# A change to a kernel

A Trainium2 kernel in raw Bass. Each change is traced through the code before it is run; then its result is given, and at the end why.

## The inputs

From the reference program:

~~~python
kernel_name = 'mk_conv_preact_d1_conv_nchw256_54c41c'
_drawn_inputs = setup_inputs
def setup_inputs(seed: int = 0):
    np.random.seed(seed)
    _w = jnp.asarray
    def _rec_inputs():
        import jax
        import jax.numpy as jnp
        _gk = jax.random.key(seed)
        x = -0.0003957 + 1 * jax.random.normal(jax.random.fold_in(_gk, 1), (64, 256, 28, 28), jnp.float32)
        return x
    x = _rec_inputs()
    def _L0_conv_setup():
        import jax, jax.numpy as jnp
        import numpy as np
        from jax import lax
        K = 8
        SCALE = 100.0
        @jax.custom_vjp
        def bin_w(x):
            return jnp.sign(x)
        def _bin_w_fwd(x):
            return (jnp.sign(x), None)
        def _bin_w_bwd(_, g):
            return (g,)
        bin_w.defvjp(_bin_w_fwd, _bin_w_bwd)
        @jax.custom_vjp
        def bin_a(x):
            return jnp.sign(x)
        def _bin_a_fwd(x):
            return (jnp.sign(x), x)
        def _bin_a_bwd(x, g):
            return (g * jnp.clip(2.0 - jnp.abs(2.0 * x), 0.0, None),)
        bin_a.defvjp(_bin_a_fwd, _bin_a_bwd)
        @jax.custom_vjp
        def sdp(m, z, rv):
            return (rv @ z)[0] + m
        def _sdp_fwd(m, z, rv):
            return ((rv @ z)[0] + m, rv)
        def _sdp_bwd(rv, g):
            grad_m = g
            grad_z = rv.T @ g[None, :] * np.sqrt(SCALE)
            return (grad_m, grad_z, jnp.zeros_like(rv))
        sdp.defvjp(_sdp_fwd, _sdp_bwd)
        def _forward(x, M, Z, alpha, rv):
            N = M.size
            m = M.reshape(N)
            z = Z.reshape(K, N)
            A = m * m + jnp.sum(z * z, axis=0) / SCALE
            inv = lax.rsqrt(A)
            m_used = m + lax.stop_gradient(m * inv - m)
            z_used = z + lax.stop_gradient(z * inv - z)
            w = sdp(m_used, z_used, rv)
            bw = bin_w(w).reshape(M.shape)
            ba = bin_a(x)
            out = lax.conv_general_dilated(ba, bw, window_strides=(1, 1), padding=((1, 1), (1, 1)), dimension_numbers=('NCHW', 'OIHW', 'NCHW'))
            return out * alpha
        key = jax.random.key(seed)
        k1, k2, k3, k4, k5 = jax.random.split(key, 5)
        x = jax.random.normal(k1, (64, 256, 28, 28), dtype=jnp.float32)
        M = jax.random.normal(k2, (256, 256, 3, 3), dtype=jnp.float32)
        Z = jax.random.normal(k3, (8, 256, 256, 3, 3), dtype=jnp.float32)
        alpha = jax.random.uniform(k4, (256, 1, 1), dtype=jnp.float32)
        rv = jax.random.normal(k5, (1, 8), dtype=jnp.float32) * np.float32(1.0 / np.sqrt(SCALE))
        return {'x': x, 'M': M, 'Z': Z, 'alpha': alpha, 'rv': rv}
    _L0_conv_all = _L0_conv_setup()
    _L0_conv_in = {k: v for k, v in _L0_conv_all.items() if k in ('M', 'Z', 'alpha', 'rv', )}
    del _L0_conv_all
    return {
        "x": x,
        "L0_conv_M": _L0_conv_in["M"],
        "L0_conv_Z": _L0_conv_in["Z"],
        "L0_conv_alpha": _L0_conv_in["alpha"],
        "L0_conv_rv": _L0_conv_in["rv"],
    }
def setup_inputs(seed=0):
    import zlib
    import numpy as np
    out = dict(_drawn_inputs(seed))
    spreads = {}
    factors = {}
    for name, (base, spread) in spreads.items():
        noise = np.random.default_rng([zlib.crc32(name.encode()), seed]).standard_normal(out[name].shape)
        drawn = base * np.exp(spread * noise) if base else spread * noise
        out[name] = jnp.asarray(drawn.astype(out[name].dtype))
    for name, factor in factors.items():
        out[name] = (out[name] * factor).astype(out[name].dtype)
    return out
~~~

## The kernel

This version passes the check below. Parts that the changes do not touch are left out, as marked.

~~~python
from contextlib import ExitStack
import concourse.bass as bass
from concourse import mybir
P = 128
ALU = mybir.AluOpType
ACT = mybir.ActivationFunctionType
BF16 = mybir.dt.bfloat16
F32 = mybir.dt.float32
F32R = mybir.dt.float32r
I32 = mybir.dt.int32
I16 = mybir.dt.int16
U16 = mybir.dt.uint16
# ... lines 13 to 17 left out
TRI = 3
BODY = 4
TOP_ROWS = 17
SPLIT = 14
# ... lines 22 to 31 stand in the diff
    HALVES = C // P
    assert H == W and HALVES == 2 and CO == C and CI == C and KH == 3 and KW == 3
# ... lines 34 to 41 left out
    TILES = TRI + 2
# ... lines 43 to 48 left out
    SLOTS = TRI * BODY
    SIGNS = (H + 2) * PITCH + 2
    TAPS = KH * KW
    CB = 32
    CW = CB * TAPS
    UNITS = HALVES * CI // CB
    LOADS = UNITS // 2
    PARTS = P // CB
    GROUP_UNITS = UNITS // HALVES
# ... lines 58 to 76 stand in the diff
    out_v = out.rearrange("n (h p) a b -> n p h (a b)", p=P)
    z_v = Z.rearrange("(q k) (h j o) i a b -> q h o k j (i a b)", k=KQ, j=KQ, o=QUAD)
    m_v = M.rearrange("o i a b -> o (i a b)")
    alpha_v = alpha.rearrange("(h p) a b -> h p (a b)", p=P)
    with ExitStack() as ctx:
        def sb(name, shape, dt):
            return ctx.enter_context(nc.sbuf_tensor(name, shape, dt))
        def psum(name, shape, dt):
            return ctx.enter_context(nc.psum_tensor(name, shape, dt))
        def sem(name):
            return ctx.enter_context(nc.semaphore(name))
        x_flat = sb("x_sb", [P, X_FLOATS], F32)
# ... lines 89 to 95 stand in the diff
        rv_sb = sb("rv_sb", [P, K], F32)
        alpha_sb = sb("alpha_sb", [P, HALVES], F32)
        ident = sb("ident", [P, 3, P], BF16)
        one = sb("one", [P, P], F32)
        hundredth = sb("hundredth", [P, QUAD], F32)
        select = sb("select", [P, KQ, QUAD], F32)
        mix = sb("mix", [P, K // KQ, QUAD], F32)
        unread = sb("unread", [P, 2, PIX], BF16)
        bn = sb("bn", [P, TRI, 4, 6], F32)
        chan = sb("chan", [P, BODY, BLOCK // 4, 4], F32)
        grp = sb("grp", [P, BODY + TRI, BLOCK // 4, 4], F32)
        by_value = sb("by_value", [P, 2, BLOCK], F32)
# ... lines 108 to 110 left out
        var = sb("var", [P, BODY, TRI, 2], F32)
        var_eps = sb("var_eps", [P, BODY, TRI, 2], F32)
        rstd = sb("rstd", [P, BODY, TRI, 2], F32)
        shift = sb("shift", [P, BODY, TRI, 2], F32)
# ... lines 115 to 122 stand in the diff
        w_sign = low_flat[:, 2 * QR * CW:2 * QR * CW + HALVES * PARTS * CW].bitcast(BF16).rearrange(
# ... lines 124 to 135 stand in the diff
        borders_zero = sem("borders_zero")
        mix_step = sem("mix_step")
        z_squares_done = sem("z_squares_done")
# ... lines 139 to 144 stand in the diff
        w_done = sem("w_done")
        w_sign_done = sem("w_sign_done")
        taps_done = sem("taps_done")
        act_wts_done = sem("act_wts_done")
        dve_wts_done = sem("dve_wts_done")
        act_sums_done = sem("act_sums_done")
        dve_sums_done = sem("dve_sums_done")
        bn_step = sem("bn_step")
        grp_step = sem("grp_step")
        grp_done = sem("grp_done")
        var_step = sem("var_step")
        var_done = sem("var_done")
        rstd_done = sem("rstd_done")
        shift_done = sem("shift_done")
        signs_done = sem("signs_done")
        first_done = sem("first_done")
        rest_done = sem("rest_done")
        part_done = sem("part_done")
        whole_done = sem("whole_done")
# ... lines 164 to 176 stand in the diff
        def bodies(eng, body):
            body(0, BODY, True, False)
# ... lines 179 to 189 left out
        END, ONE = BODY, BODY + 1
        FIRST = tuple(TILES + i for i in range(2 * TRI))
        LAST = tuple((END, b) for b in FIRST) + ((ONE, TILES), (ONE, TILES + 1))
        BEFORE = (TRIPLES - 1) * TRI * HALVES
        def first_tile(k):
            return 0 if isinstance(k, int) and k <= 0 else k * TILES + 1
        LAST_TILE = first_tile(TRIPLES - 1)
        def bank(b):
            return (b + 1) % TILES
# ... lines 199 to 215 left out
        block = ctx.enter_context(nc.Block())
        @block.sync
        def _(sp):
            def load_weights(c):
                b, h = divmod(c, HALVES)
# ... lines 221 to 234 stand in the diff
                sp.dma_start(x_sb[:, slot_of(t, j)], x_v[r * SLOTS + TRI * t + j]).then_inc(x_loaded[slot_of(t, j)], 16)
            def store(r, t, j):
                sp.wait_ge(out_done, (r * SLOTS + TRI * t + j + 1) * HALVES)
# ... lines 238 to 250 stand in the diff
                    store(r, t, 0)
                    store(r, t, 1)
                    if width(t + BODY, last) > 0:
                        load(r, t + BODY, 0, first)
# ... lines 255 to 262 left out
            for j in range(TRI):
                sp.wait_ge(out_done, BEFORE + (j + 1) * HALVES)
                store_rows(END, j, 0, H)
            sp.wait_ge(rows_done, HALVES)
            store_rows(ONE, 0, 0, H // 2)
            sp.wait_ge(out_done, N * HALVES)
            store_rows(ONE, 0, H // 2, H)
            for n in range(SLOTS):
# ... lines 271 to 318 stand in the diff
                for t in range(KW):
                    tap = ROW_ORDER[g] * KW + t
                    o = taps_ps[n][:, t * P:(t + 1) * P]
                    if h == 0:
                        pe.matmul(o, v[:, tap, :], ident[:, 0], start=t == 0, stop=False, skip_group_check=True)
                    else:
                        pe.matmul(o, v[:, tap, :], ident[:, 1], start=False, stop=False, skip_group_check=True)
                        mm = pe.matmul(o, v[:, tap, :], ident[:, 2], start=False, stop=True, skip_group_check=True)
                if h == 1:
                    mm.then_inc(taps_done, 1)
            def pack_early(n):
                pe.wait_ge(w_sign_done, GROUP_UNITS)
                if n == 1:
                    pe.wait_ge(dve_wts_done, 1)
# ... lines 333 to 336 left out
            def products(t, b, at, n0, n1):
                for n in range(n0, n1):
# ... lines 339 to 346 left out
                    mm = pe.matmul(sums_of_tile(b, at, skip, drop), wts[:, ch, kh * KW + kw], e, start=n == 0,
                                   stop=n == PRODUCTS - 1, skip_group_check=True)
                return mm
            def first_products(t, b, at, images, number, begun=0):
                need(pe, low_done, number - TILES + 1)
                if begun < TAPS:
                    pe.wait_ge(signs_done, images * HALVES - 1)
                    products(t, b, at, begun, TAPS)
                pe.wait_ge(signs_done, images * HALVES)
                products(t, b, at, TAPS, SPLIT).then_inc(first_done, 1)
            def rest_products(t, b, at, number):
                pe.wait_ge(part_done, number + 1)
# ... lines 359 to 387 stand in the diff
            for n in range(TAP_ROUNDS, HALVES * TAP_ROUNDS):
                pack(n, 1)
            products(0, FIRST[1], 1, 0, TAPS)
# ... lines 391 to 415 left out
            for i, (t, b) in enumerate(LAST):
                images = N if t == ONE else N - TRI + (b - TILES) // 2
                first_products(t, b, bank(i), images, LAST_TILE + i)
                t, b = LAST[i - 1] if i > 0 else (END - 1, TILES - 1)
                rest_products(t, b, bank(i - 1), LAST_TILE + i - 1)
            rest_products(ONE, TILES + 1, bank(len(LAST) - 1), LAST_TILE + len(LAST) - 1)
        @block.scalar
        def _(act):
# ... lines 424 to 444 stand in the diff
                ch, slot = divmod(b * 2 + c % 2, PARTS)
                nc.scalar.activation(w_sign[:, ch, h, slot * CW:(slot + 1) * CW], w[:, c % QR],
                                     ACT.Sign).then_inc(w_sign_done, 1)
            def copy_taps(n):
                ch, g = divmod(n, TAP_ROUNDS)
                act.wait_ge(taps_done, n + 1)
                nt = TAPS // TAP_ROUNDS
# ... lines 452 to 465 stand in the diff
                                     ACT.Abs_reciprocal_sqrt).then_inc(rstd_done, 1)
            def half_signs(k, g, t, j, h):
                act.wait_ge(shift_done, g + 1)
                need(act, rest_done, first_tile(k - 1))
# ... lines 470 to 474 left out
            def image_signs(k, g, t, j):
                for h in range(HALVES):
                    half_signs(k, g, t, j, h)
            def fraction(b, at, number):
                act.wait_ge(first_done, number + 1)
# ... lines 480 to 548 stand in the diff
            bodies(act, body)
            for i, (t, b) in enumerate(LAST):
                fraction(b, bank(i), LAST_TILE + i)
# ... lines 552 to 556 left out
        def _(pool):
# ... lines 558 to 580 left out
            def variance(g, t, j0, j1, spot=None):
                pool.wait_ge(grp_done, g + 1)
                v = slice(j0, j1)
                spot = t % BODY if spot is None else spot
                mean = grp[:, spot, v, 0:4:2]
                nc.gpsimd.tensor_tensor(mean_sq[:, t % BODY, v], mean, mean, ALU.mult).then_inc(var_step, 1)
# ... lines 587 to 598 left out
        def _(dve):
            dve.wait_ge(consts_loaded, 16 * (1 + HALVES))
            dve.wait_ge(const_step, 1 + KQ)
            for kq in range(K // KQ):
                nc.vector.tensor_scalar(mix[:, kq], select[:, 0], rv_sb[:, kq * KQ:kq * KQ + 1], None,
                                        ALU.mult).then_inc(mix_step, 1)
            for k in range(1, KQ):
                for kq in range(K // KQ):
                    dve.wait_ge(mix_step, (k - 1) * (K // KQ) + kq + 1)
# ... lines 608 to 638 stand in the diff
                dve.wait_ge(taps_done, n + 1)
                nt = TAPS // TAP_ROUNDS
# ... lines 641 to 646 stand in the diff
                    h, a = divmod(q, 2)
                    nc.vector.bn_stats(bn[:, i % TRI, q],
                                       x_sb[:, i, h, a * HALF_PIX:(a + 1) * HALF_PIX]).then_inc(bn_step, 1)
# ... lines 650 to 686 stand in the diff
                nc.vector.reduce_sum(group_sum[:, t % 2], by_value[:, t % 2].rearrange("p (g c) -> p g c", c=CPG),
                                     axis=mybir.AxisListType.X).then_inc(grp_step, 1)
            def group_scale(g, t):
                dve.wait_ge(grp_step, g * 3 + 2)
                nc.vector.tensor_scalar(group_mean[:, t % 2], group_sum[:, t % 2], 1.0 / CPG, None,
                                        ALU.mult).then_inc(grp_step, 1)
            def group_back(g, t, spot=None):
                spot = t % BODY if spot is None else spot
                dve.wait_ge(grp_step, g * 3 + 3)
                nc.vector.transpose(grp[:, spot].rearrange("p (g c) k -> p g (c k)", c=CPG // 4),
                                    group_mean[:, t % 2].unsqueeze(2).to_broadcast([P, BLOCK // CPG, CPG])
                                    ).then_inc(grp_done, 1)
            def negative_mean(g, t, j0, j1, spot=None):
                spot = t % BODY if spot is None else spot
                dve.wait_ge(rstd_done, g + 1)
                nc.vector.scalar_tensor_tensor(out=shift[:, t % BODY, j0:j1], in0=grp[:, spot, j0:j1, 0:4:2],
                                               scalar=-1.0, in1=rstd[:, t % BODY, j0:j1], op0=ALU.mult,
                                               op1=ALU.mult).then_inc(shift_done, 1)
            def high(v):
                return v.bitcast(I16)[..., 1::2]
            def high_sum(k, t, b, at, number):
# ... lines 708 to 710 left out
                nc.vector.scalar_tensor_tensor(out=image_tile(whole[:, t % 2], b),
                                               in0=flat_tile(conv_ps[at][:, 0:columns(b)], b),
                                               scalar=FRACTION / PACK, in1=flat_tile(fractions, b), op0=ALU.mult,
                                               op1=ALU.add).then_inc(whole_done, 1)
            def low_sum(k, t, b, at, number):
                dve.wait_ge(whole_done, number + 1)
                nc.vector.scalar_tensor_tensor(out=image_tile(low[:, t % 2], b),
                                               in0=image_tile(high(whole[:, t % 2]), b), scalar=-float(PACK),
                                               in1=flat_tile(conv_ps[at][:, 0:columns(b)], b), op0=ALU.mult,
                                               op1=ALU.add).then_inc(low_done, 1)
            def tile_sums(k, t, b, at, number):
                high_sum(k, t, b, at, number)
                low_sum(k, t, b, at, number)
            def outputs(t, j, tiles, done, r0=0, r1=H):
                dve.wait_ge(low_done, tiles)
                for h, v in ((1, high(whole[:, t % 2, j])), (0, low[:, t % 2, j])):
                    v = v.rearrange("p (a b) -> p a b", b=PITCH)[:, r0:r1, 0:W]
                    o = x_sb[:, slot_of(t, j), h].rearrange("p (a b) -> p a b", b=W)[:, r0:r1]
                    ins = nc.vector.scalar_tensor_tensor(out=o, in0=v, scalar=alpha_sb[:, h:h + 1], in1=o, op0=ALU.mult,
# ... lines 730 to 786 stand in the diff
                low_sum(0, 0, FIRST[0], 0, 0)
# ... lines 788 to 794 stand in the diff
                low_sum(0, 0, FIRST[3], 3, 3)
                negative_mean(TRI, 1, 0, TRI)
                for j in range(TRI):
                    sums(0, 2, j, lambda: None)
            def body(r, count, first, last):
                for t in range(count):
                    k = r * BODY + t
                    if first and t == 0:
                        first_triple()
# ... lines 804 to 810 stand in the diff
                        if b == turn + 1:
                            group_back(k + 3, t + 1)
                        if b >= 2 and b - 2 < later and b > 2:
                            sums(r, t + STAT_LEAD, b - 2, lambda: tile_sums(k, t, b - 2, bank(b - 2), start + b - 2))
# ... lines 815 to 823 left out
                        if b == turn:
                            group_add(k + 3, t + 1)
# ... lines 826 to 832 stand in the diff
            tile_sums(TRIPLES - 2, END - 1, TRI, bank(TRI), LAST_TILE - 2)
            group_add(TRIPLES + 2, ONE)
            group_scale(TRIPLES + 2, ONE)
            tile_sums(TRIPLES - 2, END - 1, TRI + 1, bank(TRI + 1), LAST_TILE - 1)
# ... lines 837 to 868 left out
~~~

## The check

Each version is built for the chip and then run in the instruction-level simulator with its race detector on. The run must end, and the outputs must be finite and agree with the reference within bounds. A version can fail by a data race, a semaphore race, a deadlock, NaN or inf, wrong values, a read of memory that it has not written, or a refusal by the build. The simulator fills memory that was never written with NaN and refuses most reads of bytes that still belong to an earlier tile.

## Change 1, to the kernel above

~~~diff
--- before.py
+++ after.py
@@ -22,10 +22,9 @@
 STAT_LEAD = 2
 OWN_SLOTS = 4
 ZR = 3
-SQ = 2
-MQ = 4
+MR = 2
 QR = 4
-ACT_DRAWS = 6
+ACT_DRAWS = 3
 def conv_preact(nc, x, M, Z, alpha, rv, out):
     N, C, H, W = x.shape
     K, CO, CI, KH, KW = Z.shape
@@ -58,19 +57,15 @@
     CPG = C // GROUPS
     BLOCK = 32
     assert BLOCK % CPG == 0 and TRI * 4 <= BLOCK
-    INV_LAG = 2
-    SIGN_LAG = 3
-    BUILD_AT = GROUP_UNITS + SIGN_LAG
+    BUILD_AT = GROUP_UNITS // 2
     TAP_ROUNDS = 3
     QUAD = 32
     ROW_ORDER = (1, 0, 2)
     KQ = P // QUAD
     assert K // KQ == 2 and TAPS == 9
     CONST_STEPS = 2 * 4 + 3 + 1 + 1 + KQ
-    TWIN = UNITS - 2
-    Z_DMAS = 16 * (K // KQ * KQ + 1)
+    DONE_EARLY = UNITS - 2
     PRODUCTS = HALVES * TAPS
-    EARLY = TRI
     Z_FLOATS = ZR * K * 2 * CW
     X_FLOATS = max(SLOTS * HALVES * PIX, OWN_SLOTS * HALVES * PIX + Z_FLOATS)
     x_v = x.rearrange("n (h p) a b -> n p h (a b)", p=P)
@@ -89,7 +84,7 @@
         signs = sb("signs", [P, 2 * TRI, HALVES, SIGNS], F32R)
         wts = sb("wts", [P, HALVES, TAPS, P], F32R)
         m_sb = sb("m_sb", [P, ZR, 2 * CW], F32)
-        m_sq = sb("m_sq", [P, MQ, CW], F32)
+        m_sq = sb("m_sq", [P, MR, 2 * CW], F32)
         part = sb("part", [P, TILES, 512], I32)
         whole = sb("whole", [P, 2, TRI, SPAN], I32)
         low = sb("low", [P, 2, TRI, SPAN], F32)
@@ -115,8 +110,8 @@
         x_sb = x_flat[:, 0:SLOTS * HALVES * PIX].rearrange("p (s h f) -> p s h f", h=HALVES, f=PIX)
         z_sb = x_flat[:, OWN_SLOTS * HALVES * PIX:OWN_SLOTS * HALVES * PIX + Z_FLOATS].rearrange(
             "p (r q j f) -> p r q j f", r=ZR, q=K // KQ, j=KQ)
-        z_sq = whole[:].bitcast(F32).rearrange("p r t f -> p (r t f)")[:, 0:SQ * K * CW].rearrange(
-            "p (r k f) -> p r k f", r=SQ, k=K)
+        z_sq = whole[:].bitcast(F32).rearrange("p r t f -> p (r t f)")[:, 0:2 * K * CW].rearrange(
+            "p (k f) -> p k f", k=K)
         low_flat = low[:].rearrange("p r t f -> p (r t f)")
         inv = low_flat[:, 0:QR * CW].rearrange("p (r f) -> p r f", r=QR)
         w = low_flat[:, QR * CW:2 * QR * CW].rearrange("p (r f) -> p r f", r=QR)
@@ -124,12 +119,11 @@
             "p (c h f) -> p c h f", c=HALVES, h=HALVES)
         conv_ps = [psum(f"conv_ps{i}", [P, 512], F32) for i in range(TILES)]
         wt_ps = [psum(f"wt_ps{i}", [P, 512], F32) for i in range(3)]
-        a_ps = conv_ps[3:5]
-        q_ps = [conv_ps[2], wt_ps[0], wt_ps[1]]
-        taps_ps = [wt_ps[2], wt_ps[2], wt_ps[2], wt_ps[2], wt_ps[0], a_ps[0]]
+        q_ps = [conv_ps[2], conv_ps[3], conv_ps[4], wt_ps[0]]
+        a_ps = wt_ps[1:3]
+        taps_ps = [conv_ps[1], conv_ps[1], conv_ps[1], conv_ps[2], conv_ps[3], wt_ps[1]]
         consts_loaded = sem("consts_loaded")
-        z_loaded = [sem(f"z_loaded{i}") for i in range(ZR)]
-        last_loaded = sem("last_loaded")
+        part_loaded = [[sem(f"part_loaded{p}_{i}") for i in range(ZR)] for p in range(K // KQ)]
         x_loaded = [sem(f"x_loaded{i}") for i in range(SLOTS)]
         stored = [sem(f"stored{i}") for i in range(SLOTS)]
         const_step = sem("const_step")
@@ -139,6 +133,7 @@
         dve_squares_done = sem("dve_squares_done")
         m_squares_done = sem("m_squares_done")
         q_done = sem("q_done")
+        a_first_done = sem("a_first_done")
         a_done = sem("a_done")
         a_full = sem("a_full")
         inv_done = sem("inv_done")
@@ -164,13 +159,13 @@
         low_done = sem("low_done")
         out_done = sem("out_done")
         rows_done = sem("rows_done")
-        def loaded_unit(c):
-            return z_loaded[c // 2 % ZR], Z_DMAS * (c // 2 // ZR + 1)
-        def loaded_part(p):
-            return (last_loaded, 16 * KQ) if p == 1 else (z_loaded[(LOADS - 1) % ZR],
-                                                          Z_DMAS * ((LOADS - 1) // ZR) + 16 * (KQ + 1))
-        def part_number(c, p):
-            return c + 2 * p + 1
+        def loaded(c, p):
+            return part_loaded[p][c % ZR], 16 * (KQ + 1 - p) * (c // ZR + 1)
+        def part_number(c, p, u=0):
+            return 2 * c + p + 1 + (u if c == LOADS - 1 and p == 1 else 0)
+        ALONE = (0, 1, 5)
+        def alone(n):
+            return len([i for i in ALONE if i < n]) if isinstance(n, int) else len(ALONE)
         def need(eng, s, value):
             if not (isinstance(value, int) and value <= 0):
                 eng.wait_ge(s, value)
@@ -221,14 +216,15 @@
                 need(sp, q_done, 2 * (c - ZR + 1))
                 need(sp, z_squares_done, 2 * (c - ZR + 1))
                 need(sp, dve_squares_done, 2 * (c - ZR + 1))
-                need(sp, m_squares_done, 2 * (c - ZR + 1))
+                need(sp, m_squares_done, c - ZR + 1)
                 cols = slice(b * 2 * CW, (b + 1) * 2 * CW)
                 for kq in range(K // KQ):
-                    loaded = last_loaded if c == LOADS - 1 and kq == 1 else z_loaded[c % ZR]
                     for j in range(KQ):
-                        sp.dma_start(z_sb[:, c % ZR, kq, j], z_v[kq, h, :, :, j, cols]).then_inc(loaded, 16)
+                        sp.dma_start(z_sb[:, c % ZR, kq, j], z_v[kq, h, :, :, j, cols]
+                                     ).then_inc(part_loaded[kq][c % ZR], 16)
                     if kq == 0:
-                        sp.dma_start(m_sb[:, c % ZR], m_v[h * P:(h + 1) * P, cols]).then_inc(loaded, 16)
+                        sp.dma_start(m_sb[:, c % ZR], m_v[h * P:(h + 1) * P, cols]
+                                     ).then_inc(part_loaded[kq][c % ZR], 16)
             def load(r, t, j, first):
                 if not (first and laps(t, j) == 0):
                     sp.wait_ge(stored[slot_of(t, j)], (r + laps(t, j)) * 16)
@@ -238,13 +234,13 @@
                 sp.dma_start(out_v[r * SLOTS + TRI * t + j], x_sb[:, slot_of(t, j)]).then_inc(stored[slot_of(t, j)], 16)
             for c in range(LOADS):
                 load_weights(c)
-                if c == LOADS - 6:
+                if c == 1:
                     load(0, 0, 0, True)
             for i in range(1, SLOTS):
                 if i == OWN_SLOTS:
                     sp.wait_ge(q_done, UNITS)
-                    sp.wait_ge(z_squares_done, part_number(UNITS - 1, 1))
-                    sp.wait_ge(dve_squares_done, part_number(UNITS - 1, 1))
+                    sp.wait_ge(z_squares_done, part_number(LOADS - 1, 1, 1))
+                    sp.wait_ge(dve_squares_done, part_number(LOADS - 1, 1, 1))
                 load(0, i // TRI, i % TRI, True)
             def body(r, count, first, last):
                 for t in range(count):
@@ -271,48 +267,37 @@
                 sp.wait_ge(stored[n], 16 * (len(range(n, N, SLOTS)) + (1 if n == slot_of(ONE, 0) else 0)))
         @block.tensor
         def _(pe):
-            def q_sums(c, kq):
-                cols = slice(c % 2 * CW, (c % 2 + 1) * CW)
-                for j in range(KQ):
-                    mm = pe.matmul(q_ps[c % 3][j * QUAD:(j + 1) * QUAD, 0:CW], mix[:, kq],
-                                   z_sb[:, c // 2 % ZR, kq, j, cols], start=kq == 0, stop=kq == K // KQ - 1)
-                if kq == 0:
+            def q_sums(c, p):
+                pe.wait_ge(*loaded(c, p))
+                for u in range(2):
+                    unit, cols = 2 * c + u, slice(u * CW, (u + 1) * CW)
+                    if p == 0:
+                        need(pe, w_done, unit - 3)
                     for j in range(KQ):
-                        pe.matmul(q_ps[c % 3][j * QUAD:(j + 1) * QUAD, 0:CW], one[:, j * QUAD:(j + 1) * QUAD],
-                                  m_sb[:, c // 2 % ZR, cols], start=False, stop=False)
-                return mm
-            def unit_q(c):
-                pe.wait_ge(*loaded_unit(c))
-                need(pe, w_done, c - 2)
-                q_sums(c, 0)
-                q_sums(c, 1).then_inc(q_done, 1)
-            def first_q(c):
-                pe.wait_ge(*loaded_part(0))
-                need(pe, w_done, c - 2)
-                q_sums(c, 0)
-            def second_q(c):
-                pe.wait_ge(*loaded_part(1))
-                q_sums(c, 1).then_inc(q_done, 1)
-            def a_sums(c, kq):
-                for j in range(KQ):
-                    mm = pe.matmul(a_ps[c % 2][j * QUAD:(j + 1) * QUAD, 0:CW], hundredth[:],
-                                   z_sq[:, c % SQ, kq * KQ + j], start=kq == 0, stop=kq == K // KQ - 1)
-                return mm
-            def unit_a(c):
-                pe.wait_ge(z_squares_done, c + 1)
-                pe.wait_ge(dve_squares_done, c + 1)
-                need(pe, a_full, c - 1)
-                a_sums(c, 0)
-                a_sums(c, 1).then_inc(a_done, 1)
-            def first_a(c):
-                pe.wait_ge(z_squares_done, part_number(c, 0))
-                pe.wait_ge(dve_squares_done, part_number(c, 0))
-                need(pe, a_full, c - 1)
-                a_sums(c, 0)
-            def second_a(c):
-                pe.wait_ge(z_squares_done, part_number(c, 1))
-                pe.wait_ge(dve_squares_done, part_number(c, 1))
-                a_sums(c, 1).then_inc(a_done, 1)
+                        mm = pe.matmul(q_ps[unit % 4][j * QUAD:(j + 1) * QUAD, 0:CW], mix[:, p],
+                                       z_sb[:, c % ZR, p, j, cols], start=p == 0, stop=p == 1)
+                    if p == 1:
+                        mm.then_inc(q_done, 1)
+                if p == 0:
+                    for u in range(2):
+                        for j in range(KQ):
+                            pe.matmul(q_ps[(2 * c + u) % 4][j * QUAD:(j + 1) * QUAD, 0:CW],
+                                      one[:, j * QUAD:(j + 1) * QUAD], m_sb[:, c % ZR, u * CW:(u + 1) * CW],
+                                      start=False, stop=False)
+            def a_sums(c, p):
+                for u in range(2):
+                    unit = 2 * c + u
+                    pe.wait_ge(z_squares_done, part_number(c, p, u))
+                    pe.wait_ge(dve_squares_done, part_number(c, p, u))
+                    if p == 0:
+                        need(pe, a_full, unit - 1)
+                    for j in range(KQ):
+                        mm = pe.matmul(a_ps[u][j * QUAD:(j + 1) * QUAD, 0:CW], hundredth[:],
+                                       z_sq[:, p * KQ + j, u * CW:(u + 1) * CW], start=p == 0, stop=p == 1)
+                    if p == 1:
+                        mm.then_inc(a_done, 1)
+                    elif u == 1:
+                        mm.then_inc(a_first_done, 1)
             def pack(n, h):
                 ch, g = divmod(n, TAP_ROUNDS)
                 v = w_sign[:, ch, h].rearrange("p (i t) -> p t i", t=TAPS)
@@ -359,29 +344,20 @@
                 products(t, b, at, SPLIT, PRODUCTS).then_inc(rest_done, 1)
             pe.wait_ge(const_step, CONST_STEPS)
             pe.wait_ge(mix_step, K)
-            for c in range(TWIN):
-                unit_q(c)
-                if c >= 1:
-                    unit_a(c - 1)
+            for c in range(LOADS):
+                for p in range(K // KQ):
+                    q_sums(c, p)
+                    a_sums(c, p)
                 if BUILD_AT <= c < BUILD_AT + TAP_ROUNDS:
                     pack_early(c - BUILD_AT)
-            first_q(TWIN)
-            unit_a(TWIN - 1)
-            first_q(TWIN + 1)
-            first_a(TWIN)
-            first_a(TWIN + 1)
-            second_q(TWIN)
-            second_q(TWIN + 1)
-            second_a(TWIN)
-            second_a(TWIN + 1)
-            pe.wait_ge(dve_wts_done, 2)
-            pe.wait_ge(w_sign_done, TWIN)
+            pe.wait_ge(w_done, DONE_EARLY)
+            pe.wait_ge(w_sign_done, DONE_EARLY)
             pack(TAP_ROUNDS, 0)
-            pe.wait_ge(w_done, TWIN)
             pack(TAP_ROUNDS + 1, 0)
-            pe.wait_ge(a_full, TWIN + 1)
+            pe.wait_ge(a_full, UNITS - 1)
             pack(TAP_ROUNDS + 2, 0)
             pe.wait_ge(act_wts_done, 1)
+            pe.wait_ge(dve_wts_done, 2)
             pe.wait_ge(signs_done, 1)
             products(0, FIRST[0], 0, 0, TAPS)
             pe.wait_ge(w_sign_done, UNITS)
@@ -424,21 +400,19 @@
             act.dma_start(rv_sb[:], rv.to_broadcast([P, K])).then_inc(consts_loaded, 16)
             for h in range(HALVES):
                 act.dma_start(alpha_sb[:, h:h + 1], alpha_v[h]).then_inc(consts_loaded, 16)
-            def squares(c, k0, k1):
-                z = z_sb[:, c // 2 % ZR].rearrange("p q j f -> p (q j) f")[:, k0:k1, c % 2 * CW:(c % 2 + 1) * CW]
-                nc.scalar.activation(z_sq[:, c % SQ, k0:k1], z, ACT.Square).then_inc(z_squares_done, 1)
-            def unit_squares(c):
-                act.wait_ge(*loaded_unit(c))
-                need(act, a_done, c - SQ + 1)
-                squares(c, 0, ACT_DRAWS)
-            def part_squares(c, p):
-                act.wait_ge(*loaded_part(p))
-                need(act, a_done, c - SQ + 1)
-                squares(c, p * KQ, (p + 1) * KQ - 1)
+            def part_squares(c, p, c0=0, c1=2 * CW):
+                act.wait_ge(*loaded(c, p))
+                if p == 0:
+                    need(act, a_first_done, c)
+                else:
+                    need(act, a_done, 2 * c)
+                nc.scalar.activation(z_sq[:, p * KQ:p * KQ + ACT_DRAWS, c0:c1], z_sb[:, c % ZR, p, 0:ACT_DRAWS, c0:c1],
+                                     ACT.Square).then_inc(z_squares_done, 1)
             def unit_inv(c):
                 act.wait_ge(a_full, c + 1)
                 need(act, w_done, c - QR + 1)
-                nc.scalar.activation(inv[:, c % QR], m_sq[:, c % MQ], ACT.Abs_reciprocal_sqrt).then_inc(inv_done, 1)
+                nc.scalar.activation(inv[:, c % QR], m_sq[:, c // 2 % MR, c % 2 * CW:(c % 2 + 1) * CW],
+                                     ACT.Abs_reciprocal_sqrt).then_inc(inv_done, 1)
             def unit_sign(c):
                 act.wait_ge(w_done, c + 1)
                 b, h = divmod(c // 2, HALVES)
@@ -452,14 +426,16 @@
                 g = ROW_ORDER[g]
                 nc.scalar.activation(wts[:, ch, g * nt:(g + 1) * nt].rearrange("p t o -> p (t o)"),
                                      taps_ps[n][:, 0:nt * P], ACT.Copy).then_inc(act_wts_done, 1)
-            def sums(r, t, j):
+            def sums(r, t, j, block=None):
+                block = t % BODY if block is None else block
                 act.wait_ge(x_loaded[slot_of(t, j)], (r + laps(t, j) + 1) * 16)
-                need(act, act_sums_done, (r * SLOTS + TRI * t + j - EARLY) * 2)
+                n = r * SLOTS + TRI * t + j
+                need(act, act_sums_done, (n - alone(n)) * 2)
                 x0 = x_sb[:, slot_of(t, j), 0]
                 nc.scalar.activation(unread[:, 0], x0, ACT.Copy, scale=1.0 / PIX,
-                                     accum_out=chan[:, t % BODY, j, 0:1]).then_inc(act_sums_done, 1)
+                                     accum_out=chan[:, block, j, 0:1]).then_inc(act_sums_done, 1)
                 nc.scalar.activation(unread[:, 1], x0, ACT.Square, scale=1.0 / W,
-                                     accum_out=chan[:, t % BODY, j, 1:2]).then_inc(act_sums_done, 1)
+                                     accum_out=chan[:, block, j, 1:2]).then_inc(act_sums_done, 1)
             def deviation(g, t, j0, j1):
                 act.wait_ge(var_done, g + 1)
                 nc.scalar.activation(rstd[:, t % BODY, j0:j1], var_eps[:, t % BODY, j0:j1],
@@ -480,69 +456,89 @@
                 need(act, whole_done, number - TILES + 1)
                 nc.scalar.activation(part[:, at, 0:columns(b)], conv_ps[at][:, 0:columns(b)], ACT.Copy,
                                      scale=-FRACTION / PACK, bias=FRACTION / 2).then_inc(part_done, 1)
-            for c in range(TWIN):
-                if c >= INV_LAG:
-                    unit_inv(c - INV_LAG)
-                if c >= SIGN_LAG:
-                    unit_sign(c - SIGN_LAG)
-                unit_squares(c)
-                if c == TWIN - 4:
+            for c in range(LOADS - 1):
+                part_squares(c, 0)
+                if c >= 1:
+                    unit_inv(2 * c - 2)
+                    unit_inv(2 * c - 1)
+                if c == BUILD_AT + 2:
+                    copy_taps(1)
+                part_squares(c, 1)
+                if c >= 1:
+                    unit_sign(2 * c - 2)
+                    unit_sign(2 * c - 1)
+                if c == LOADS - 4:
                     deviation(0, 0, 0, 1)
                     act.wait_ge(borders_zero, 1)
-                if c == TWIN - 3:
+                if c == LOADS - 3:
                     half_signs(0, 0, 0, 0, 0)
-                if c == TWIN - 2:
+                if c == LOADS - 2:
                     half_signs(0, 0, 0, 0, 1)
-                if c == BUILD_AT + 2:
-                    copy_taps(1)
-            unit_inv(TWIN - 2)
-            unit_sign(TWIN - 3)
-            part_squares(TWIN, 0)
-            unit_sign(TWIN - 2)
-            part_squares(TWIN + 1, 0)
-            unit_inv(TWIN - 1)
-            part_squares(TWIN, 1)
-            unit_sign(TWIN - 1)
-            part_squares(TWIN + 1, 1)
-            unit_inv(TWIN)
-            unit_inv(TWIN + 1)
-            unit_sign(TWIN)
-            unit_sign(TWIN + 1)
+            part_squares(LOADS - 1, 0)
+            unit_inv(UNITS - 4)
+            unit_inv(UNITS - 3)
+            part_squares(LOADS - 1, 1, 0, CW)
+            part_squares(LOADS - 1, 1, CW, 2 * CW)
+            unit_sign(UNITS - 4)
+            unit_inv(UNITS - 2)
+            unit_sign(UNITS - 3)
+            unit_inv(UNITS - 1)
+            unit_sign(UNITS - 2)
+            unit_sign(UNITS - 1)
             for n in range(TAP_ROUNDS, HALVES * TAP_ROUNDS):
                 copy_taps(n)
             def first_triple():
+                sums(0, 0, 2, BODY - 1)
                 fraction(FIRST[0], 0, 0)
                 deviation(1, 0, 1, 2)
                 fraction(FIRST[1], 1, 1)
                 image_signs(0, 1, 0, 1)
-                sums(0, 1, 0)
-                fraction(FIRST[2], 2, 2)
                 deviation(2, 0, 2, TRI)
                 image_signs(0, 2, 0, 2)
+                fraction(FIRST[2], 2, 2)
+                sums(0, 1, 0)
+                fraction(FIRST[3], 3, 3)
                 sums(0, 1, 1)
-                fraction(FIRST[3], 3, 3)
-                sums(0, 1, 2)
                 fraction(FIRST[4], 4, 4)
                 deviation(TRI, 1, 0, TRI)
                 image_signs(1, TRI, 1, 0)
                 fraction(FIRST[5], 0, 5)
                 image_signs(1, TRI, 1, 1)
+                image_signs(1, TRI, 1, 2)
+            def second_triple():
+                fraction(0, bank(0), first_tile(1))
                 sums(0, 2, 0)
                 sums(0, 2, 1)
-                image_signs(1, TRI, 1, 2)
+                fraction(1, bank(1), first_tile(1) + 1)
                 sums(0, 2, 2)
+                fraction(2, bank(2), first_tile(1) + 2)
+                sums(0, 3, 0)
+                deviation(TRI + 1, 2, 0, TRI)
+                image_signs(2, TRI + 1, 2, 0)
+                fraction(3, bank(3), first_tile(1) + 3)
+                image_signs(2, TRI + 1, 2, 1)
+                fraction(4, bank(4), first_tile(1) + 4)
+                image_signs(2, TRI + 1, 2, 2)
+                sums(0, 3, 1)
+                sums(0, 3, 2)
             def body(r, count, first, last):
                 for t in range(count):
                     k = r * BODY + t
                     if first and t == 0:
                         first_triple()
                         continue
+                    if first and t == 1:
+                        second_triple()
+                        continue
                     later, then = width(t + STAT_LEAD, last), width(t + 1, last)
+                    late = first and t == 2
                     for b in range(TILES):
-                        if b < later:
+                        if b < later and not late:
                             sums(r, t + STAT_LEAD, b)
                         fraction(b, bank(b), first_tile(k) + b)
-                        if b == (2 if first and t == 1 else 1):
+                        if b < later and late:
+                            sums(r, t + STAT_LEAD, b)
+                        if b == (2 if late else 1):
                             deviation(k + 3, t + 1, 0, then)
                         if 2 <= b < 2 + then:
                             image_signs(k + 1, k + 3, t + 1, b - 2)
@@ -608,31 +604,29 @@
                     nc.vector.scalar_tensor_tensor(out=mix[:, kq], in0=select[:, k],
                                                    scalar=rv_sb[:, kq * KQ + k:kq * KQ + k + 1], in1=mix[:, kq],
                                                    op0=ALU.mult, op1=ALU.add).then_inc(mix_step, 1)
-            def squares(c, k0, k1):
-                z = z_sb[:, c // 2 % ZR].rearrange("p q j f -> p (q j) f")[:, k0:k1, c % 2 * CW:(c % 2 + 1) * CW]
-                nc.vector.tensor_tensor(z_sq[:, c % SQ, k0:k1], z, z, ALU.mult).then_inc(dve_squares_done, 1)
-            def unit_squares(c):
-                dve.wait_ge(*loaded_unit(c))
-                need(dve, a_done, c - SQ + 1)
-                squares(c, ACT_DRAWS, K)
-            def part_squares(c, p):
-                dve.wait_ge(*loaded_part(p))
-                need(dve, a_done, c - SQ + 1)
-                squares(c, (p + 1) * KQ - 1, (p + 1) * KQ)
-            def unit_m_squares(c):
-                need(dve, inv_done, c - MQ + 1)
-                m = m_sb[:, c // 2 % ZR, c % 2 * CW:(c % 2 + 1) * CW]
-                nc.vector.tensor_tensor(m_sq[:, c % MQ], m, m, ALU.mult).then_inc(m_squares_done, 1)
+            def part_squares(c, p, c0=0, c1=2 * CW):
+                dve.wait_ge(*loaded(c, p))
+                if p == 0:
+                    need(dve, a_first_done, c)
+                else:
+                    need(dve, a_done, 2 * c)
+                z = z_sb[:, c % ZR, p, ACT_DRAWS:KQ, c0:c1]
+                nc.vector.tensor_tensor(z_sq[:, p * KQ + ACT_DRAWS:(p + 1) * KQ, c0:c1], z, z,
+                                        ALU.mult).then_inc(dve_squares_done, 1)
+            def m_squares(c):
+                need(dve, inv_done, 2 * (c - MR + 1))
+                nc.vector.tensor_tensor(m_sq[:, c % MR], m_sb[:, c % ZR], m_sb[:, c % ZR],
+                                        ALU.mult).then_inc(m_squares_done, 1)
             def unit_a_sum(c):
                 dve.wait_ge(a_done, c + 1)
-                dve.wait_ge(m_squares_done, c + 1)
-                nc.vector.tensor_tensor(m_sq[:, c % MQ], a_ps[c % 2][:, 0:CW], m_sq[:, c % MQ],
-                                        ALU.add).then_inc(a_full, 1)
+                dve.wait_ge(m_squares_done, c // 2 + 1)
+                m = m_sq[:, c // 2 % MR, c % 2 * CW:(c % 2 + 1) * CW]
+                nc.vector.tensor_tensor(m, a_ps[c % 2][:, 0:CW], m, ALU.add).then_inc(a_full, 1)
             def unit_w(c):
                 dve.wait_ge(inv_done, c + 1)
                 dve.wait_ge(q_done, c + 1)
                 need(dve, w_sign_done, c - QR + 1)
-                nc.vector.tensor_tensor(w[:, c % QR], q_ps[c % 3][:, 0:CW], inv[:, c % QR],
+                nc.vector.tensor_tensor(w[:, c % QR], q_ps[c % 4][:, 0:CW], inv[:, c % QR],
                                         ALU.mult).then_inc(w_done, 1)
             def copy_taps(n):
                 ch, g = divmod(n, TAP_ROUNDS)
@@ -641,6 +635,8 @@
                 g = ROW_ORDER[g]
                 nc.vector.tensor_copy(wts[:, ch, g * nt:(g + 1) * nt].rearrange("p t o -> p (t o)"),
                                       taps_ps[n][:, 0:nt * P]).then_inc(dve_wts_done, 1)
+            def steps(n):
+                return alone(n) * 6 + (n - alone(n)) * 3
             def stats_of_both(i, q0, q1):
                 dve.wait_ge(x_loaded[i], 16)
                 for q in range(q0, q1):
@@ -650,37 +646,41 @@
             def sums_of_both(i):
                 t, j = divmod(i, TRI)
                 v, c = bn[:, j], chan[:, t, j]
-                dve.wait_ge(bn_step, i * 6 + 4)
+                dve.wait_ge(bn_step, steps(i) + 4)
                 for h in range(HALVES):
                     nc.vector.bn_aggr(c[:, 2 * h:2 * h + 2],
                                       v[:, 2 * h:2 * h + 2].rearrange("p c k -> p (c k)")).then_inc(bn_step, 1)
-                dve.wait_ge(bn_step, i * 6 + 6)
+                dve.wait_ge(bn_step, steps(i) + 6)
                 for h in range(HALVES):
                     ins = nc.vector.scalar_tensor_tensor(out=c[:, 2 * h + 1:2 * h + 2], in0=c[:, 2 * h:2 * h + 1],
                                                          scalar=c[:, 2 * h:2 * h + 1], in1=c[:, 2 * h + 1:2 * h + 2],
                                                          op0=ALU.mult, op1=ALU.add)
                 ins.then_inc(dve_sums_done, 1)
-            def sums(r, t, j, between):
+            def half_stats(r, t, j):
                 dve.wait_ge(x_loaded[slot_of(t, j)], (r + laps(t, j) + 1) * 16)
-                c = chan[:, t % BODY, j]
-                n = EARLY * 6 + (r * SLOTS + TRI * t + j - EARLY) * 3
                 for a in range(2):
                     nc.vector.bn_stats(bn[:, j, a], x_sb[:, slot_of(t, j), 1, a * HALF_PIX:(a + 1) * HALF_PIX]
                                        ).then_inc(bn_step, 1)
-                dve.wait_ge(bn_step, n + 2)
-                between()
+                dve.wait_ge(bn_step, steps(r * SLOTS + TRI * t + j) + 2)
+            def half_sums(r, t, j, block=None):
+                c = chan[:, t % BODY if block is None else block, j]
+                n = steps(r * SLOTS + TRI * t + j)
                 nc.vector.bn_aggr(c[:, 2:4], bn[:, j, 0:2].rearrange("p c k -> p (c k)")).then_inc(bn_step, 1)
                 dve.wait_ge(bn_step, n + 3)
                 nc.vector.scalar_tensor_tensor(out=c[:, 3:4], in0=c[:, 2:3], scalar=c[:, 2:3], in1=c[:, 3:4],
                                                op0=ALU.mult, op1=ALU.add).then_inc(dve_sums_done, 1)
+            def sums(r, t, j, between):
+                half_stats(r, t, j)
+                between()
+                half_sums(r, t, j)
             def bounded(g, t, j0, j1):
                 dve.wait_ge(var_step, (g + 1) * 2)
                 nc.vector.tensor_scalar(var_eps[:, t % BODY, j0:j1], var[:, t % BODY, j0:j1], 0.0, GN_EPS, ALU.max,
                                         ALU.add).then_inc(var_done, 1)
-            def group_turn(g, t, images):
-                need(dve, act_sums_done, (images - EARLY) * 2)
+            def group_turn(g, t, images, block=None):
+                need(dve, act_sums_done, (images - alone(images)) * 2)
                 dve.wait_ge(dve_sums_done, images)
-                nc.vector.transpose(by_value[:, t % 2], chan[:, t % BODY].rearrange("p j k -> p (j k)")
+                nc.vector.transpose(by_value[:, t % 2], chan[:, t % BODY if block is None else block].rearrange("p j k -> p (j k)")
                                     ).then_inc(grp_step, 1)
             def group_add(g, t):
                 dve.wait_ge(grp_step, g * 3 + 1)
@@ -730,57 +730,50 @@
                                                          op1=ALU.add)
                     if done is not None:
                         ins.then_inc(done, 1)
-            def group_steps(g, t, images, spot):
-                group_turn(g, t, images)
+            def group_steps(g, t, images, spot, block=None):
+                group_turn(g, t, images, block)
                 group_add(g, t)
                 group_scale(g, t)
                 group_back(g, t, spot)
-            for c in range(TWIN):
-                if c >= INV_LAG:
-                    unit_w(c - INV_LAG)
-                unit_squares(c)
-                unit_m_squares(c)
+            for c in range(LOADS - 1):
+                part_squares(c, 0)
+                m_squares(c)
                 if c >= 1:
-                    unit_a_sum(c - 1)
-                if c == TWIN - 8:
-                    stats_of_both(0, 0, 2)
-                if c == TWIN - 7:
-                    stats_of_both(0, 2, 4)
-                    sums_of_both(0)
-                    group_turn(0, 0, 1)
-                if c == TWIN - 6:
-                    group_add(0, 0)
-                    group_scale(0, 0)
-                    group_back(0, 0, BODY)
-                if c == TWIN - 5:
-                    bounded(0, 0, 0, 1)
-                if c == TWIN - 4:
-                    negative_mean(0, 0, 0, 1, BODY)
+                    unit_w(2 * c - 2)
+                    unit_w(2 * c - 1)
                 if c == BUILD_AT + 1:
                     copy_taps(0)
-            unit_w(TWIN - 2)
-            part_squares(TWIN, 0)
-            unit_m_squares(TWIN)
-            unit_a_sum(TWIN - 1)
+                part_squares(c, 1)
+                if c == 2:
+                    stats_of_both(0, 0, 4)
+                if c == 3:
+                    sums_of_both(0)
+                    group_steps(0, 0, 1, BODY)
+                if c == LOADS - 4:
+                    bounded(0, 0, 0, 1)
+                unit_a_sum(2 * c)
+                unit_a_sum(2 * c + 1)
+                if c == LOADS - 4:
+                    negative_mean(0, 0, 0, 1, BODY)
+            part_squares(LOADS - 1, 0)
+            m_squares(LOADS - 1)
+            unit_w(UNITS - 4)
+            unit_w(UNITS - 3)
+            part_squares(LOADS - 1, 1, 0, CW)
+            part_squares(LOADS - 1, 1, CW, 2 * CW)
             copy_taps(2)
-            part_squares(TWIN + 1, 0)
-            unit_m_squares(TWIN + 1)
-            unit_w(TWIN - 1)
-            part_squares(TWIN, 1)
-            part_squares(TWIN + 1, 1)
-            unit_a_sum(TWIN)
-            unit_a_sum(TWIN + 1)
-            unit_w(TWIN)
-            unit_w(TWIN + 1)
+            unit_a_sum(UNITS - 2)
+            unit_a_sum(UNITS - 1)
+            unit_w(UNITS - 2)
+            unit_w(UNITS - 1)
             stats_of_both(1, 0, 4)
             sums_of_both(1)
             group_steps(1, 0, 2, BODY + 1)
-            stats_of_both(2, 0, 1)
+            half_stats(0, 0, 2)
             bounded(1, 0, 1, 2)
             negative_mean(1, 0, 1, 2, BODY + 1)
-            stats_of_both(2, 1, 4)
-            sums_of_both(2)
-            group_steps(2, 0, TRI, BODY + 2)
+            half_sums(0, 0, 2, BODY - 1)
+            group_steps(2, 0, TRI, BODY + 2, BODY - 1)
             def first_triple():
                 high_sum(0, 0, FIRST[0], 0, 0)
                 bounded(2, 0, 2, TRI)
@@ -788,7 +781,9 @@
                 negative_mean(2, 0, 2, TRI, BODY + 2)
                 sums(0, 1, 0, lambda: tile_sums(0, 0, FIRST[1], 1, 1))
                 sums(0, 1, 1, lambda: None)
-                sums(0, 1, 2, lambda: tile_sums(0, 0, FIRST[2], 2, 2))
+                stats_of_both(2 * TRI - 1, 0, 4)
+                sums_of_both(2 * TRI - 1)
+                tile_sums(0, 0, FIRST[2], 2, 2)
                 group_steps(TRI, 1, 2 * TRI, 1)
                 high_sum(0, 0, FIRST[3], 3, 3)
                 bounded(TRI, 1, 0, TRI)
@@ -804,7 +799,7 @@
                         continue
                     later, then = width(t + STAT_LEAD, last), width(t + 1, last)
                     start = first_tile(k)
-                    turn = 1 if first and t == 1 else 0
+                    turn = {1: 3, 2: 1}.get(t, 0) if first else 0
                     for b in range(TILES):
                         if b == turn:
                             group_turn(k + 3, t + 1, k * TRI + TRI + then)
@@ -826,7 +821,7 @@
                             group_scale(k + 3, t + 1)
                         if b == turn + 1:
                             bounded(k + 3, t + 1, 0, then)
-                        if b == turn + 2:
+                        if b == min(turn + 2, TILES - 1):
                             negative_mean(k + 3, t + 1, 0, then)
             bodies(dve, body)
             group_turn(TRIPLES + 2, ONE, N)
~~~

### Trace

1. The diff, in order:
 - Constants: `SQ`, `MQ` go, `MR = 2`, `ACT_DRAWS = 3`, `BUILD_AT = 4`, `DONE_EARLY = 14`.
 - Buffers: `m_sq` becomes [P,2,576]; `z_sq` becomes k×576.
 - PSUM: `q_ps`, `a_ps`, `taps_ps` are reassigned.
 - Semaphores: `part_loaded[p][i]`, `a_first_done`; helpers `loaded`, `part_number`, `alone`.
 - Sync: new thresholds, and x slot 0 loads after weight load 1.
 - PE: `q_sums(c,p)`, `a_sums(c,p)`, pack waits.
 - ACT: part squares, inverse, sign order, `second_triple`, late sums.
 - DVE: part squares, `half_stats`, `half_sums`, `steps`, block argument, turn.

2. Sizes. `CW`=288, `UNITS`=16, `LOADS`=8, `KQ`=4. `m_sq` was 4·288 and is 2·576 floats, the same. `z_sq` takes 2·8·288=4608 floats of `whole`, as before, and 8·576=4608. Each q or a output is 288 fp32 and each taps round 384, under the 512 of a bank.

3. Load counts. Part 0 receives four z DMAs and one m DMA, 80 per load; part 1 receives 64. `16 * (KQ + 1 - p) * (c // ZR + 1)` gives 80 and 64 for c=0, 240 and 192 for c=7. Could increments of load c+3 mix with a wait for c? Sync first waits `q_done`, `z_squares_done`, `dve_squares_done` at 2(c+1) and `m_squares_done` at c+1. Every waiter on load c has therefore passed.

4. Square counts. Loads 0..6 give 14 increments per engine; load 7 part 0 makes 15, its halves 16 and 17. `part_number` gives (7,0)=15, (7,1,0)=16, (7,1,1)=17. Slots 4 and up, which overlay z, wait for 17, 17 and `q_done` 16.

5. `z_sq` reuse. Part 0 of load c waits `a_first_done` >= c, that is PE's part-0 reads of load c-1. Part 1 waits `a_done` >= 2c. ACT writes draws 0..2 and DVE draw 3 of each part, so all eight are written.

6. `m_sq` and `inv` reuse. `m_squares(c)` overwrites load c-2, units 2c-4 and 2c-3, and waits `inv_done` >= 2c-2. `unit_inv(n)` waits `w_done` >= n-3 over four slots. Both are exact.

7. PSUM of the prologue. q banks: unit%4 to conv 2,3,4 and wt 0; unit u waits `w_done` >= u-3, so unit u-4 is read. a banks are wt 1,2; unit u waits `a_full` >= u-1. Each quadrant gets start at p=0 and then accumulates; the `one` matmuls lie between with start False. The Trainium skill on PSUM says that zero regions are per bank and quadrant, so the four quadrants do not clear each other.

8. Taps banks. Rounds 0,1,2 use conv 1, separated by `dve_wts_done` 1 and a left-out wait for n=2. Round 3 uses conv 2 (last q unit 12), round 4 conv 3 (unit 13): `w_done` >= 14 covers both. Round 5 uses wt 1, last a unit 14: `a_full` >= 15. Products into conv 1 follow `dve_wts_done` >= 2 and `act_wts_done` >= 1, so all three copies are out. Could tile 2 enter conv 2 before round 3 is copied? Tile 0's second-half products n=9..13 read those channel-1 taps, so the lines ahead must already wait for rounds 3 and 4; those lines are left out. conv 4 held unit 14, covered by `w_sign_done` 16.

9. Prologue deadlock, middle trip c=4. PE q(4,0) wants `w_done` 5 and 6, made by DVE in c=3. ACT `unit_inv(6)`, `unit_inv(7)` want `a_full` 8, made at the end of DVE c=3. DVE `unit_w(7)` wants inverse 8; ACT signs 6 and 7 follow, making 8. PE `pack_early(0)` then goes. DVE copies round 0 in c=5, PE packs round 1 after c=5, ACT copies it in c=6, PE packs round 2 after c=6, DVE copies it in the tail. No link points backwards. Last trip: ACT `unit_inv(14)` wants `a_full` 15, from DVE after `copy_taps(2)`, whose pack precedes PE's c=7. It closes.

10. Image 0. DVE stats in c=2 and groups in c=3, bounded in c=4, ACT deviation at the end of c=4, DVE `negative_mean` at the end of c=4, signs in c=5 and 6. Bounded precedes ACT's wait; order holds.

11. Step counts. `steps(2)`=12, matching two full images at 6. Half image 2 ends at 15=`steps(3)`. Images 3,4 reach 21=`steps(5)`; the full image 5 waits 25 and 27, and `steps(6)`=27. ACT counts: n=3 waits 2, n=4 waits 4, n=6 waits 6; group turns with 3 and 6 images wait 2 and 6. For a symbolic n, `alone` is 3 as in the old formula.

12. `chan` block 3. ACT writes j=2 there while DVE may transpose block 0 for group 1; different blocks, so no conflict. `group_steps(2, ..., BODY - 1)` transposes all of block 3, including j=0,1 not yet computed. Are those bytes written? The initial fill is in left-out lines; j>=3 of every block is never computed yet always transposed, so each block has some fill, and block 0 was read with j=1,2 pending. A fill covering j=0,1 of block 3 is likely but not printed. Only j=2 is used afterwards. ACT rewrites block 3 in `second_triple`, after `var_done` 4, later than that transpose.

13. First triple. ACT signs of image 2 wait shift 3; DVE gives it after tile 0, which needs fraction 0 only. DVE `group_steps(TRI)` waits ACT count 6, whose last sum follows fraction 3; PE first products of tile 3 need only image 1's signs and part 2. Tile 2's sums need part 3, already given. No cycle.

14. Second triple. DVE turn is 3: group turn at b=3 wants ACT count 12, after fraction 7. Bounded and `negative_mean` fall at b=4, with `min(turn + 2, 4)`. ACT waits there after fraction number 8. The printed `tile_sums(k, t, b - 2, ...)` needs tile 8: rest(8) follows first(9), which needs `low_done` 5, tile 4, done early in this triple. Signs into triple 0's slots wait `rest_done` 6. It closes.

15. Third triple. ACT sums of image 14 precede deviation 5, and need slot 2 reloaded. Outputs of triple 0 precede DVE's first write to `whole[0]` of t=2, before `negative_mean` 5 at b=3. Group turn wants 18, given by the end of `second_triple`.

16. Forecast: no fault found. The riskiest new access is the whole-block transpose of `chan` block 3, closed for its live column by `act_sums_done` 2 and `dve_sums_done` 3, with the fill unseen. The riskiest wait is the delayed group of triple 2, closed by step 14. A pass is expected.

Verdict before the run: it passes the check (chance of passing: 83 in 100).

### Result

The version passed the check.

## Why change 1 passed

A near version failed with a data race:

~~~text
RaceCondition: Single-core race (core 0)
READ(chan) without proper synchronization with prior op WRITE(chan) which is Activation instruction #60, but this READ is only synchronized with Activation instructions through #54.
Prior Instruction I-2810 : ACT Activation wait:S[x_loaded2]>=16 out=[dt.bfloat16@unread_set:[[1568, 128], [1, 784]], dt.float32@chan_set+8:[[128, 128], [1, 1]]] in=[dt.float32@x_sb_set+3136:[[20096, 128], [1, 784]], 0, 0.0012755102040816326, 0] func=ActivationFunctionType.Copy  update:S[act_sums_done]++1
[cut]
~~~

From that version to this one:

~~~diff
--- before.py
+++ after.py
@@ -427,5 +427,6 @@
                 nc.scalar.activation(wts[:, ch, g * nt:(g + 1) * nt].rearrange("p t o -> p (t o)"),
                                      taps_ps[n][:, 0:nt * P], ACT.Copy).then_inc(act_wts_done, 1)
-            def sums(r, t, j):
+            def sums(r, t, j, block=None):
+                block = t % BODY if block is None else block
                 act.wait_ge(x_loaded[slot_of(t, j)], (r + laps(t, j) + 1) * 16)
                 n = r * SLOTS + TRI * t + j
@@ -433,7 +434,7 @@
                 x0 = x_sb[:, slot_of(t, j), 0]
                 nc.scalar.activation(unread[:, 0], x0, ACT.Copy, scale=1.0 / PIX,
-                                     accum_out=chan[:, t % BODY, j, 0:1]).then_inc(act_sums_done, 1)
+                                     accum_out=chan[:, block, j, 0:1]).then_inc(act_sums_done, 1)
                 nc.scalar.activation(unread[:, 1], x0, ACT.Square, scale=1.0 / W,
-                                     accum_out=chan[:, t % BODY, j, 1:2]).then_inc(act_sums_done, 1)
+                                     accum_out=chan[:, block, j, 1:2]).then_inc(act_sums_done, 1)
             def deviation(g, t, j0, j1):
                 act.wait_ge(var_done, g + 1)
@@ -488,5 +489,5 @@
                 copy_taps(n)
             def first_triple():
-                sums(0, 0, 2)
+                sums(0, 0, 2, BODY - 1)
                 fraction(FIRST[0], 0, 0)
                 deviation(1, 0, 1, 2)
@@ -661,8 +662,8 @@
                     nc.vector.bn_stats(bn[:, j, a], x_sb[:, slot_of(t, j), 1, a * HALF_PIX:(a + 1) * HALF_PIX]
                                        ).then_inc(bn_step, 1)
-            def half_sums(r, t, j):
-                c = chan[:, t % BODY, j]
+                dve.wait_ge(bn_step, steps(r * SLOTS + TRI * t + j) + 2)
+            def half_sums(r, t, j, block=None):
+                c = chan[:, t % BODY if block is None else block, j]
                 n = steps(r * SLOTS + TRI * t + j)
-                dve.wait_ge(bn_step, n + 2)
                 nc.vector.bn_aggr(c[:, 2:4], bn[:, j, 0:2].rearrange("p c k -> p (c k)")).then_inc(bn_step, 1)
                 dve.wait_ge(bn_step, n + 3)
@@ -677,8 +678,8 @@
                 nc.vector.tensor_scalar(var_eps[:, t % BODY, j0:j1], var[:, t % BODY, j0:j1], 0.0, GN_EPS, ALU.max,
                                         ALU.add).then_inc(var_done, 1)
-            def group_turn(g, t, images):
+            def group_turn(g, t, images, block=None):
                 need(dve, act_sums_done, (images - alone(images)) * 2)
                 dve.wait_ge(dve_sums_done, images)
-                nc.vector.transpose(by_value[:, t % 2], chan[:, t % BODY].rearrange("p j k -> p (j k)")
+                nc.vector.transpose(by_value[:, t % 2], chan[:, t % BODY if block is None else block].rearrange("p j k -> p (j k)")
                                     ).then_inc(grp_step, 1)
             def group_add(g, t):
@@ -730,6 +731,6 @@
                     if done is not None:
                         ins.then_inc(done, 1)
-            def group_steps(g, t, images, spot):
-                group_turn(g, t, images)
+            def group_steps(g, t, images, spot, block=None):
+                group_turn(g, t, images, block)
                 group_add(g, t)
                 group_scale(g, t)
@@ -772,6 +773,6 @@
             bounded(1, 0, 1, 2)
             negative_mean(1, 0, 1, 2, BODY + 1)
-            half_sums(0, 0, 2)
-            group_steps(2, 0, TRI, BODY + 2)
+            half_sums(0, 0, 2, BODY - 1)
+            group_steps(2, 0, TRI, BODY + 2, BODY - 1)
             def first_triple():
                 high_sum(0, 0, FIRST[0], 0, 0)
~~~

The easiest place to break is DVE's group 1 turn while ACT handles image 2. `group_steps(1, 0, 2, BODY + 1)` transposes all of `chan` block 0. Its ACT wait is `(images - alone(images)) * 2` = (2 - 2) * 2 = 0, so `need` emits nothing. ACT may by then be in `sums(0, 0, 2, BODY - 1)`. That argument keeps it safe: the sums land in block 3. Their reader, `group_steps(2, 0, TRI, BODY + 2, BODY - 1)`, waits `act_sums_done` 2 and `dve_sums_done` 3.

The near version called `sums(0, 0, 2)`. Its message names I-2810, an ACT Copy waiting on `x_loaded2` and writing `chan_set+8`. With 4 values per image, that is block 0, j=2, value 0. The reader is not named; it is likely group 1's transpose, since group 2's waits for count 2. That transpose spans the whole block, though only image 1's column matters. The rule, from the code and the message: a read needs an order against every write to the bytes it covers, useful or not. The later reuse of block 3 by ACT's `sums(0, 3, 0)` comes after `deviation(TRI, 1, 0, TRI)`, whose `var_done` 4 follows DVE's transpose of block 3.

On a chip. No chip run of this version is shown, and a pass in the simulator leaves that open.

The trace in hindsight. The forecast was right. Step 12 decided it: ACT's column goes to block 3 while group 1 reads block 0, and the reuse of block 3 is closed by `var_done` 4. It did not state that group 1's ACT wait is zero, so that in this version the separate block is what keeps ACT's sums of image 2 away from group 1's read. Steps 8 and 13 rest on left-out lines (the waits before channel-1 products, the order of first and rest products), and step 12 on an unseen fill of `chan`. The pass settles for the simulator that block 3's early columns were written when transposed and that the order of copies and products holds.

To carry over. When an image's statistics move to another engine without a wait for that engine, check every whole-block read of the shared buffer, including reads that use only other columns of the block.
